# A change to a kernel

A Trainium2 kernel in raw Bass. Each change is traced through the code before it is run; then its result is given, and at the end why.

## The inputs

From the reference program:

~~~python
kernel_name = 'mk_conv_preact_d1_conv_nchw256_ec19a6'
_drawn_inputs = setup_inputs
def setup_inputs(seed: int = 0):
    np.random.seed(seed)
    _w = jnp.asarray
    def _rec_inputs():
        import jax
        import jax.numpy as jnp
        _gk = jax.random.key(seed)
        x = -0.0002422 + 1 * jax.random.normal(jax.random.fold_in(_gk, 1), (16, 256, 80, 80), jnp.float32)
        return x
    x = _rec_inputs()
    def _L0_conv_setup():
        import jax, jax.numpy as jnp
        import numpy as np
        NUM_HEADS = 8
        key = jax.random.key(seed)
        ks = jax.random.split(key, 6)
        B, C, H, W = (16, 256, 80, 80)
        N = H * W
        x = jax.random.normal(ks[0], (B, C, H, W), dtype=jnp.float32)
        qkv_w = jax.random.normal(ks[1], (3 * C, C), dtype=jnp.float32) * C ** (-0.5)
        qkv_b = jax.random.normal(ks[2], (3 * C,), dtype=jnp.float32) * 0.02
        pos_enc = jax.random.normal(ks[3], (1, N, C), dtype=jnp.float32) * 0.02
        proj_w = jax.random.normal(ks[4], (C, C), dtype=jnp.float32) * C ** (-0.5)
        proj_b = jax.random.normal(ks[5], (C,), dtype=jnp.float32) * 0.02
        return {'x': x, 'qkv_w': qkv_w, 'qkv_b': qkv_b, 'pos_enc': pos_enc, 'proj_w': proj_w, 'proj_b': proj_b}
    _L0_conv_all = _L0_conv_setup()
    _L0_conv_in = {k: v for k, v in _L0_conv_all.items() if k in ('qkv_w', 'qkv_b', 'pos_enc', 'proj_w', 'proj_b', )}
    del _L0_conv_all
    return {
        "x": x,
        "L0_conv_qkv_w": _L0_conv_in["qkv_w"],
        "L0_conv_qkv_b": _L0_conv_in["qkv_b"],
        "L0_conv_pos_enc": _L0_conv_in["pos_enc"],
        "L0_conv_proj_w": _L0_conv_in["proj_w"],
        "L0_conv_proj_b": _L0_conv_in["proj_b"],
    }
def setup_inputs(seed=0):
    import zlib
    import numpy as np
    out = dict(_drawn_inputs(seed))
    spreads = {}
    factors = {'L0_conv_pos_enc': 8.0, 'L0_conv_proj_b': 2.705}
    for name, (base, spread) in spreads.items():
        noise = np.random.default_rng([zlib.crc32(name.encode()), seed]).standard_normal(out[name].shape)
        drawn = base * np.exp(spread * noise) if base else spread * noise
        out[name] = jnp.asarray(drawn.astype(out[name].dtype))
    for name, factor in factors.items():
        out[name] = (out[name] * factor).astype(out[name].dtype)
    return out
~~~

## The kernel

This version passes the check below. Parts that the changes do not touch are left out, as marked.

~~~python
from contextlib import ExitStack
import numpy as np
import concourse.bass as bass
from concourse import mybir
B, C, H, W = 16, 256, 80, 80
N = H * W
HEADS = 8
HD = C // HEADS
P = 128
CC = C // P
GROUP = C // 32
BLK = 512
HALF = BLK // 2
TILES = HALF // P
NBLK = 1 + N // BLK
LAST = NBLK - 1
NHB = N // HALF
HPC = P // HD
# ... lines 19 to 23 left out
def build(nc, x, wqk_d, wv_d, pw_d, bq_d, bk_d, bv_d, pb_d, pos, ident_d, gavg_d, hmask_d, bmask_d, esel_d, posb_d, y):
# ... lines 25 to 30 left out
    with ctx:
        def sb(name, shape, dt=F32):
            return ctx.enter_context(nc.sbuf_tensor(name, shape, dt))
        def ps(name, shape):
            return ctx.enter_context(nc.psum_tensor(name, shape, F32))
        def sem(name):
            return ctx.enter_context(nc.semaphore(name))
# ... lines 38 to 43 left out
        posb = sb("posb", [P, 3, TILES * C])
        q = sb("q", [P, QSLOTS, CC, BLK])
        q_tail = sb("q_tail", [P, 2, CC, HALF])
        xn = sb("xn", [P, 2, CC, BLK])
        hl = sb("hl", [P, 4, 2, CC, BLK], F32R)
        hl_tail = sb("hl_tail", [P, 2, CC, HALF], F32R)
        xt = sb("xt", [P, 2, 2, TILES, C], F32R)
        kk = sb("kk", [P, 2, TILES, 2, C], F32R)
        kt = sb("kt", [P, 2, TILES * C])
        kacc = sb("kacc", [P, TILES, C])
        uhl = sb("uhl", [P, 2, CC, BLK], F32R)
        wqk = sb("wqk", [P, 2, CC, 2 * C], F32R)
# ... lines 56 to 58 left out
        zb = sb("zb", [P, 2, CC, BLK])
        zt = sb("zt", [P, 2, BLK])
        mhl = sb("mhl", [P, 2, CC, C], F32R)
        mt = sb("mt", [P, CC, C])
# ... lines 63 to 70 left out
        bq, bv, pb = (biases[:, i, :] for i in range(3))
# ... lines 72 to 76 left out
        gdev = sb("gdev", [P, CC])
        gvar = sb("gvar", [P, CC])
        gtmp = sb("gtmp", [P, CC])
# ... lines 80 to 95 stand in the diff
        xr_landed = [sem(f"xr_landed{i}") for i in range(4)]
        y_stored = [sem(f"y_stored{i}") for i in range(4)]
        pos_landed = [sem(f"pos_landed{i}") for i in range(3)]
        pos_stored = [sem(f"pos_stored{i}") for i in range(3)]
        pos_added = sem("pos_added")
# ... lines 101 to 114 left out
        xl_ready = sem("xl_ready")
        t_done = sem("t_done")
        k_done = sem("k_done")
        g_done = sem("g_done")
        q_done = sem("q_done")
        q_saved = sem("q_saved")
        xth_ready = sem("xth_ready")
        xtl_ready = sem("xtl_ready")
        kt_ready = sem("kt_ready")
        kr_ready = sem("kr_ready")
        kh_ready = sem("kh_ready")
        kl_ready = sem("kl_ready")
        ks_done = sem("ks_done")
# ... lines 128 to 131 left out
        gt_ready = sem("gt_ready")
# ... lines 133 to 135 left out
        m_sum = sem("m_sum")
        mh_ready = sem("mh_ready")
        ml_ready = sem("ml_ready")
        den_done = sem("den_done")
        zt_ready = sem("zt_ready")
        z_stored = [sem(f"z_stored{i}") for i in range(2)]
        zb_landed = [sem(f"zb_landed{i}") for i in range(2)]
        rc_ready = sem("rc_ready")
        u_ready = sem("u_ready")
        uh_ready = sem("uh_ready")
        ul_ready = sem("ul_ready")
        o_done = sem("o_done")
        out_ready = sem("out_ready")
        wqk_raw = xr[:, 0]
# ... lines 150 to 155 stand in the diff
            return bass.ds(t * BLK, size(t))
        def x_part(b, t):
            return x[b, :, :, tokens(t)].rearrange("c p n -> p c n")
# ... lines 159 to 175 left out
            return 16 if t == LAST else 16 * (t // 7 + 1)
        def res_of(n, t):
            return last_of(t) if n == B - 1 else xr_of(t)
# ... lines 179 to 184 stand in the diff
        def xn_of(n, t):
            return xn[:, (NBLK * n + t) % 2, :, 0:size(t)]
        def par(n, h):
            return (NHB * n + h) % 2
        def zb_of(n, t):
            return zb[:, (NBLK * n + t) % 2, :, 0:size(t)]
        def half_no(n, h):
            return NHB * n + h + 1
        def blk_no(n, t):
            return NBLK * n + t + 1
        def two_no(n, t, m):
            return CC * (NBLK * n + t) + m + 1
# ... lines 197 to 200 left out
        def pos_slot(n, h):
            return (NHB * n + h) % 3
        def pos_no(n, h):
            return 16 * ((NHB * n + h) // 3 + 1)
# ... lines 205 to 210 left out
        def wait(eng, s, v):
            if v > 0:
                eng.wait_ge(s, v)
        def first(n):
            return n == 0
        def has_out(n, t):
            return n > 1 or (n == 1 and t >= 3)
        def has_u(n, t):
            return n > 1 or (n == 1 and t >= 2)
# ... lines 220 to 223 left out
        def out_of(n, t):
            return back(n, t, 3)
        def u_of(n, t):
            return back(n, t, 2)
        def zb_at(n, t):
            return back(n, t, 1)
        def q_at(n, t):
            return (n, t - 2) if t >= 2 else (n - 1, t + NBLK - 2)
# ... lines 232 to 243 left out
        def _(sp):
# ... lines 245 to 251 left out
            def load_last(t):
                s = last_slot(t)
                if t in (4, 5, 6):
                    sp.wait_ge(y_stored[t - 4], landed3(B - 2, t + 5))
                elif 7 <= t < LAST:
                    sp.wait_ge(y_last[s], last_no(t) - 16)
                sp.dma_start(last_of(t), x_part(B - 1, t)).then_inc(x_last[s], 16)
# ... lines 259 to 267 left out
            def store_y(n, t):
                wait(sp, out_ready, two_no(n, t, CC - 1))
                sp.dma_start(y[n, :, :, tokens(t)].rearrange("c p n -> p c n"), xr_of(t)).then_inc(y_stored[slot3(t)], 16)
            def load_pos(n, h):
                if n == 1:
                    sp.wait_ge(pos_stored[h % 3], pos_no(0, h))
                src = pos if first(n) else posb_d
                sp.dma_start(posb[:, pos_slot(n, h), :], src[h, :, :]).then_inc(pos_landed[pos_slot(n, h)], 16)
            def next_pos(n, h):
                if first(n):
                    sp.wait_ge(pos_added, h + 1)
                    sp.dma_start(posb_d[h, :, :], posb[:, pos_slot(n, h), :]).then_inc(pos_stored[pos_slot(n, h)], 16)
                wait(sp, kt_ready, half_no(n, h) - 1)
                if first(n) and h > 0:
                    sp.wait_ge(pos_stored[(h - 1) % 3], pos_no(0, h - 1))
                elif n == 1 and h == 0:
                    sp.wait_ge(pos_stored[(NHB - 1) % 3], pos_no(0, NHB - 1))
                if h + 2 < NHB:
                    load_pos(n, h + 2)
                elif n + 1 < B:
                    load_pos(n + 1, h + 2 - NHB)
            def store_z(n, g):
                if n > 0:
                    t = 7 if g == 0 else LAST
# ... lines 292 to 306 stand in the diff
                    load_xs(n, s + 2)
                elif s < LAST and n + 1 < B:
                    load_xs(n + 1, s + 2 - LAST)
            def next_xa(n, t):
                wait(sp, xn_ready, blk_no(n, t))
                if t < LAST - 2:
                    load_xa(n, t + 2)
                elif t < LAST and n + 1 < B:
                    load_xa(n + 1, t + 2 - LAST)
            def step(n, t):
# ... lines 317 to 326 left out
                if n == B - 1 and t == 1:
                    sp.wait_ge(stats_done, NBLK * (B - 1))
                    for i in (0, 1, LAST):
                        load_last(i)
                if first(n) and t == 3:
                    load_xa(1, 0)
                    load_xa(1, 1)
                if t == 8 and not first(n):
                    wait(sp, xn_ready, NBLK * n)
                    load_xa(n, LAST)
                if not first(n) and t < LAST:
                    next_xa(n, t + 1)
                elif n + 1 < B and t == LAST:
# ... lines 340 to 346 stand in the diff
                    load_zb(n - 1, 0)
                if t == 5 and not first(n):
                    store_z(n - 1, 1)
# ... lines 350 to 352 left out
            for t in range(NBLK):
                if t >= 4:
                    sp.wait_ge(x_first[t % 4], 16 * (t // 4))
                sp.dma_start(q_of(0, t), x_part(0, t)).then_inc(x_first[t % 4], 16)
# ... lines 357 to 364 left out
            for dst, src in late:
                sp.dma_start(dst, src).then_inc(late_loaded, 16)
# ... lines 367 to 372 left out
                batch(n)
            load_xr(B - 2, LAST)
            load_zb(B - 2, LAST)
# ... lines 376 to 395 stand in the diff
            for s in range(3):
                sp.wait_ge(y_stored[s], 16 * (NBLK - 1) // 3 * (B - 1))
            sp.wait_ge(y_stored[3], 16 * (B - 1))
# ... lines 399 to 401 left out
        def _(pe):
            mm = nc.tensor.matmul
# ... lines 404 to 412 left out
            def transpose_and_k(n, h):
# ... lines 414 to 423 left out
                for i in range(TILES):
                    s = tok + i * P
                    terms = [(c, a, w) for c in range(CC) for a, w in ((0, 0), (0, 1), (1, 0))]
                    for j, (c, a, w) in enumerate(terms):
                        last = mm(psK[:, par(n, h), i * C:(i + 1) * C], hl_of(t)[:, a, c, s:s + P], wqk[:, w, c, C:2 * C],
                                  start=(j == 0), stop=(j == len(terms) - 1))
                last.then_inc(k_done, 1)
            def gram(n, h):
                if h == 0:
                    wait(pe, gt_ready, n)
                pe.wait_ge(xtl_ready, half_no(n, h))
                pe.wait_ge(kl_ready, half_no(n, h))
                hp = par(n, h)
                for i in range(TILES):
                    for c in range(CC):
                        mm(psG[:, c, :], xt[:, hp, 0, i, c * P:(c + 1) * P], kk[:, hp, i, :, :],
                           start=(h == 0 and i == 0), stop=False)
                        last = mm(psG[:, c, C:2 * C], xt[:, hp, 1, i, c * P:(c + 1) * P], kk[:, hp, i, 0, :],
# ... lines 442 to 451 stand in the diff
                pe.wait_ge(swin_ready, n + 1)
                pe.wait_ge(q_saved, two_no(n, 7 if g == 0 else LAST, CC - 1))
                blocks = range(8) if g == 0 else range(8, NBLK)
                for s in range(2):
                    for c in range(CC):
                        w = WIN - 8 * s - 4 * c
                        for j in range(4):
                            t = 8 * g + 4 * s + j
                            if t in blocks:
                                k = size(t)
                                final = t + 4 not in blocks and c == CC - 1
                                last = mm(bank[32 * j:32 * j + 32, 0:k], swin[:, c, w:w + 32], q_of(n, t)[:, c, :],
                                          start=(s == 0 and c == 0), stop=final)
# ... lines 465 to 470 stand in the diff
                for m in range(CC):
                    bank_free(m)
# ... lines 473 to 479 stand in the diff
                pe.wait_ge(ks_done, NHB * (n + 1))
                for c in range(CC):
                    for i in range(TILES):
                        last = mm(bank[:, c:c + 1], kacc[:, i, c * P:(c + 1) * P], ones,
                                  start=(i == 0), stop=(i == TILES - 1))
                last.then_inc(ksum_done, 1)
            def kv_product(n, bank):
                pe.wait_ge(ksc_ready, n + 1)
                pe.wait_ge(gt_ready, n + 1)
                for c in range(CC):
                    for i in range(CC):
                        last = mm(bank[:, c * P:(c + 1) * P], wv[:, i, c * P:(c + 1) * P], mt[:, i, c * P:(c + 1) * P],
                                  start=(i == 0), stop=(i == CC - 1))
                last.then_inc(kv_done, 1)
            def m_product(n, bank):
                pe.wait_ge(kvm_ready, n + 1)
                for c in range(CC):
                    last = mm(bank[:, c * C:(c + 1) * C], kvm[:, c, :], pw[:, c, :], start=True, stop=True)
                last.then_inc(m_done, 1)
            def query_a(n, t):
                qn, qt = q_at(n, t)
                wait(pe, q_saved, two_no(qn, qt, 0) - CC)
                if n > 0 and n < B and t in (1, 3):
                    pe.wait_ge(zt_ready, 2 * (n - 1) + (1 if t == 1 else 2))
                query(qn, qt, 0, 2)
            def query_b(n, t):
                qn, qt = q_at(n, t)
                if has_out(n, t):
                    on, ot = out_of(n, t)
                    pe.wait_ge(out_ready, two_no(on, ot, 0 if ot != LAST else CC - 1))
                else:
                    wait(pe, q_saved, two_no(qn, qt, 1) - CC)
                query(qn, qt, 1, 0)
            def out_step(n, t, u):
                on, ot = out_of(n, t)
                qn, qt = q_at(n, t)
                def bank_free(m):
                    if m == 0:
                        pe.wait_ge(q_saved, two_no(qn, qt, 0) - 1)
                    elif ot == 0:
                        pe.wait_ge(m_sum, on + 1)
                    elif ot != LAST:
                        pe.wait_ge(out_ready, two_no(on, ot, m) - CC)
                        if ot == LAST - 1 and n < B:
                            pe.wait_ge(kvm_ready, on + 2)
                        elif ot == 7 and on + 2 < B:
                            pe.wait_ge(gn_step, 10 * (on + 2) + 2)
                        elif ot == 8 and on + 2 < B:
                            pe.wait_ge(gn_step, 10 * (on + 2) + 5)
                output(on, ot, u, psX[:, 0:2], bank_free)
            def step(n, t):
                transpose_and_k(n, 2 * t)
                if t:
# ... lines 533 to 538 stand in the diff
                    out_step(n, t, uhl)
                if t < LAST:
                    transpose_and_k(n, 2 * t + 1)
                    if t == 0 and not first(n):
                        wait(pe, out_ready, two_no(n - 2, LAST - 2, CC - 1))
                        key_sums(n - 1, psX[:, 1])
                    gram(n, 2 * t)
                if has_q(n, t):
                    query_b(n, t)
                if t == 0 and not first(n):
                    kv_product(n - 1, psX[:, 1])
                    pe.wait_ge(q_saved, two_no(*q_at(n, t), 0))
# ... lines 551 to 559 left out
                if t in (9, 10) and n + 1 < B:
                    if not first(n):
                        on, ot = out_of(n, t)
                        pe.wait_ge(out_ready, two_no(on, ot, CC - 1))
# ... lines 564 to 570 left out
            def bias_product():
                pe.wait_ge(bvm_ready, 1)
                for c in range(CC):
# ... lines 574 to 605 stand in the diff
            pe.wait_ge(w_low, 1)
            for n in range(B):
# ... lines 608 to 610 left out
        def _(dve):
            v = nc.vector
            def gn_channels(n):
                dve.wait_ge(first_stats, NBLK)
                wait(dve, stats_done, NBLK * n)
                v.memset(landing[:], 0.0)
                for c in range(CC):
                    last = v.bn_aggr(mv[:, c, :], stats[:, c, :, :].rearrange("p t s -> p (t s)"))
# ... lines 619 to 631 left out
            def gn_rstd(n):
# ... lines 633 to 641 left out
                wait(dve, xn_ready, NBLK * n)
                v.tensor_tensor(rstd[:], grs[:], gdev[:], ALU.mult).then_inc(gn_step, 1)
                dve.wait_ge(gn_step, 10 * n + 10)
                v.scalar_tensor_tensor(out=nbias[:], in0=gmean[:], scalar=-1.0, in1=rstd[:],
                                       op0=ALU.mult, op1=ALU.mult).then_inc(gn_ready, 1)
            def block_stats(n, t):
# ... lines 648 to 650 left out
                for c in range(CC):
                    last = v.bn_stats(stats[:, c, t, :], xs_of(t)[:, c, :])
                last.then_inc(stats_done, 1)
# ... lines 654 to 668 stand in the diff
                hp = par(n, h)
                dve.wait_ge(kh_ready, half_no(n, h))
                v.scalar_tensor_tensor(out=kk[:, hp, :, 1, :], in0=psK[:, hp, :].rearrange("p (i n) -> p i n", i=TILES),
                                       scalar=0.0, in1=kk[:, hp, :, 0, :].bitcast(F32),
                                       op0=ALU.max, op1=ALU.subtract).then_inc(kl_ready, 1)
            def residual(n, t, banks):
                k = size(t)
                if n == B - 1:
                    dve.wait_ge(x_last[last_slot(t)], last_no(t))
                else:
                    dve.wait_ge(xr_landed[slot3(t)], landed3(n, t))
                for m in range(CC):
                    dve.wait_ge(o_done, two_no(n, t, CC - 1 if t == LAST else m))
                    src = banks[:, 0, m * HALF:m * HALF + k] if t == LAST else banks[:, m, 0:k]
                    xs_ = res_of(n, t)[:, m, :]
                    v.scalar_tensor_tensor(out=xs_, in0=src, scalar=pb[:, m:m + 1], in1=xs_,
                                           op0=ALU.add, op1=ALU.add).then_inc(out_ready, 1)
# ... lines 686 to 694 left out
            def kv_masked(n, bank):
                dve.wait_ge(kv_done, n + 1)
                kvt = bank[:, 0:CC * P].rearrange("p (c n) -> p c n", c=CC)
                for h in range(HPC):
                    d = slice(h * HD, (h + 1) * HD)
                    last = v.tensor_copy(kvm[d, :, d], kvt[d, :, d])
                last.then_inc(kvm_ready, 1)
            def m_total(n, bank):
                dve.wait_ge(m_done, n + 1)
                for c in range(CC):
                    last = v.scalar_tensor_tensor(out=mt[:, c, :], in0=bpb[:, c, :], scalar=ksc[:, c:c + 1],
                                                  in1=bank[:, c * C:(c + 1) * C], op0=ALU.mult, op1=ALU.add)
# ... lines 707 to 713 stand in the diff
                    v.reciprocal(zt[:, g, i * HALF:(i + 1) * HALF], zt[:, g, i * HALF:(i + 1) * HALF]).then_inc(rc_ready, 1)
            def step(n, t):
                junction = not first(n)
                if t == 1 and junction:
                    kv_masked(n - 1, psX[:, 1])
                x_low_t(n, 2 * t)
                key_add(n, 2 * t)
                if t == 1 and junction:
                    invert(n - 1, 0)
                if t == 2 and junction:
                    m_total(n - 1, psX[:, 1])
                for sn, s in stats_at(n, t):
                    block_stats(sn, s)
# ... lines 727 to 733 stand in the diff
                    invert(n - 1, 1, (t - 3,))
                if t < LAST:
                    x_low_t(n, 2 * t + 1)
                    key_add(n, 2 * t + 1)
                    if t == 0 and junction:
                        key_scale(n - 1, psX[:, 1])
# ... lines 740 to 753 left out
            def late_setup(t):
                if t == 2:
                    dve.wait_ge(late_loaded, 16 * 6)
                if t == 5:
                    for c in range(CC):
                        last = v.tensor_scalar(bvm[:, c, :], bmask, bv[:, c:c + 1], None, ALU.mult)
                    last.then_inc(bvm_ready, 1)
                if t == 7:
                    dve.wait_ge(bpb_done, 1)
                    v.tensor_copy(bpb[:].rearrange("p c n -> p (c n)"), psX[:, 1, :]).then_inc(setup_done, 1)
# ... lines 764 to 791 stand in the diff
            v.memset(swin[:], 0.0)
            def first_x(t):
                dve.wait_ge(x_first[t % 4], 16 * (t // 4 + 1))
                for c in range(CC):
                    last = v.bn_stats(stats[:, c, t, :], q_of(0, t)[:, c, :])
                last.then_inc(first_stats, 1)
# ... lines 798 to 807 left out
        def _(act):
            a = nc.scalar.activation
            def gn_root(n):
                act.wait_ge(gn_step, 10 * n + 5)
                a(gtmp[:], gvar[:], ACT.Sqrt).then_inc(gn_sqrt, 1)
            def normalise(n, t):
                src = q_of(0, t) if first(n) else xa_of(t)
                if not first(n):
                    act.wait_ge(xa_landed[slot2(t)], landed2(n - 1, t))
                act.wait_ge(gn_ready, n + 1)
                used = NHB * n + (2 * t - 2 if t else -1)
                wait(act, t_done, used)
                wait(act, xl_ready, used)
                for c in range(CC):
                    last = a(xn_of(n, t)[:, c, :], src[:, c, :], ACT.Identity,
                             bias=nbias[:, c:c + 1], scale=rstd[:, c:c + 1])
                last.then_inc(xn_ready, 1)
            def xn_high(n, t):
                if t == LAST:
                    wait(act, q_done, two_no(n - 1, LAST, 1))
                elif t >= 4:
                    act.wait_ge(q_done, two_no(n, t - 4, 1))
                else:
                    wait(act, q_done, two_no(n - 1, t + 8, 1))
                act.wait_ge(xn_ready, blk_no(n, t))
                a(hl_of(t)[:, 0, :, :], xn_of(n, t), ACT.Copy).then_inc(xh_ready, 1)
# ... lines 834 to 840 stand in the diff
                a(kk[:, par(n, h), :, 0, :], psK[:, par(n, h), :].rearrange("p (i n) -> p i n", i=TILES),
                  ACT.Relu).then_inc(kh_ready, 1)
            def key_keep(n, h):
                wait(act, ks_done, half_no(n, h) - 2)
# ... lines 845 to 854 stand in the diff
                a(u[:, 0, :, 0:size(t)], q_of(n, t), ACT.Copy).then_inc(uh_ready, 1)
            def u_step(n, t):
                un, ut = u_of(n, t)
                u_high(un, ut, uhl, two_no(un, ut, 1) - CC)
            def g_copy(n):
                act.wait_ge(g_done, NHB * (n + 1))
                wait(act, ml_ready, n)
                if first(n):
                    act.wait_ge(pos_added, NHB)
                a(mt[:], psG[:, :, C:2 * C], ACT.Copy).then_inc(gl_copied, 1)
            def z_plus(n, g, bank):
                act.wait_ge(den_done, 2 * n + g + 1)
                wait(act, z_stored[g], 16 * n)
                a(zt[:, g, :], bank, ACT.Identity, bias=zeps).then_inc(zt_ready, 1)
            def m_high(n):
# ... lines 870 to 930 stand in the diff
                batch(n)
            finish(B)
        @block.gpsimd
        def _(pool):
            g = nc.gpsimd
            def xn_low(n, t):
                pool.wait_ge(xh_ready, blk_no(n, t))
                for h in halves(t):
                    s = slice(h % 2 * HALF, h % 2 * HALF + HALF)
                    g.tensor_tensor(hl_of(t)[:, 1, :, s], xn_of(n, t)[:, :, s], hl_of(t)[:, 0, :, s],
                                    ALU.subtract).then_inc(xl_ready, 1)
            def key_sum(n, h):
                if h == 0:
                    return
                both = kacc[:].rearrange("p i n -> p (i n)")
                pool.wait_ge(kr_ready, half_no(n, h))
                if h == 1:
                    wait(pool, ksum_done, n)
                    g.tensor_tensor(both, kt[:, 0, :], kt[:, 1, :], ALU.add).then_inc(ks_done, 2)
# ... lines 950 to 955 stand in the diff
            def u_low(n, t, u):
# ... lines 957 to 986 stand in the diff
    x = np.ascontiguousarray(inputs["x"])
    qkv_w = np.asarray(inputs["L0_conv_qkv_w"])
# ... lines 989 to 992 left out
    same_head = (chan[:, None] // HD == chan[None, :] // HD)
    row = 32 * np.arange(CC)[None, :, None] + 4 * np.arange(GRP1)[:, None, None] + (chan // HD)[None, None, :]
# ... lines 995 to 1016 left out
    posb = nc.dram_tensor("pos_plus_bk", (NHB, P, TILES * C), f32, kind="Internal").ap()
# ... lines 1018 to 1021 left out
~~~

## The check

Each version is built for the chip and then run in the instruction-level simulator with its race detector on. The run must end, and the outputs must be finite and agree with the reference within bounds. A version can fail by a data race, a semaphore race, a deadlock, NaN or inf, wrong values, a read of memory that it has not written, or a refusal by the build. The simulator fills memory that was never written with NaN and refuses most reads of bytes that still belong to an earlier tile.

## Change 1, to the kernel above

~~~diff
--- before.py
+++ after.py
@@ -80,16 +80,19 @@
         grs = sb("grs", [P, CC])
         rstd = sb("rstd", [P, CC])
         nbias = sb("nbias", [P, CC])
-        psG = ps("psG", [P, CC, BLK])
-        psT = ps("psT", [P, BLK])
-        psK = ps("psK", [P, 2, BLK])
-        psX = ps("psX", [P, 3, BLK])
+        banks8 = ps("banks8", [P, 8, BLK])
+        psG = banks8[:, 0:2, :]
+        psX = banks8[:, 2:5, :]
+        psT = banks8[:, 5, :]
+        psK = banks8[:, 6:8, :]
+        pairs = (psK, banks8[:, 4:6, :])
         zd = nc.dram_tensor("z_rows", (2, P, BLK), F32, kind="Internal").ap()
         g_loaded = sem("g_loaded")
         w_loaded = sem("w_loaded")
         late_loaded = sem("late_loaded")
         x_last = [sem(f"x_last{i}") for i in range(8)]
         y_last = [sem(f"y_last{i}") for i in range(8)]
+        z_last = [sem(f"z_last{i}") for i in range(5)]
         x_first = [sem(f"x_first{i}") for i in range(4)]
         xs_landed = [sem(f"xs_landed{i}") for i in range(3)]
         xa_landed = [sem(f"xa_landed{i}") for i in range(3)]
@@ -150,6 +153,11 @@
         bmask = zt[:, 0, 0:P]
         bvm = zt[:, 1, 0:CC * P].rearrange("p (c n) -> p c n", c=CC)
         bk_b = mt
+        mhl_last = hl_tail[:]
+        u_last_of = [hl[:, 2], hl[:, 3], xt[:].rearrange("p a b i n -> p (a b i n)").rearrange("p (a c n) -> p a c n", a=2, c=CC),
+                     kk[:].rearrange("p a i b n -> p (a i b n)").rearrange("p (a c n) -> p a c n", a=2, c=CC),
+                     hl[:, 0], hl[:, 1], uhl[:]]
+        z_places = [xn[:, 0], xn[:, 1], kt[:], zb[:, 0], zb[:, 1]]
         def size(t):
             return HALF if t == LAST else BLK
         def tokens(t):
@@ -179,6 +187,8 @@
         def hl_of(t):
             return tail_or(hl_tail[:], hl, t, 4)
         def q_of(n, t):
+            if (n, t) == (B - 1, LAST - 1):
+                return posb[:, 0:CC]
             return q_tail[:, n % 2] if t == LAST else q[:, ((NBLK - 1) * n + t) % QSLOTS]
         def q_gone(n, t):
             return (n - 2, LAST) if t == LAST else divmod((NBLK - 1) * n + t - QSLOTS, NBLK - 1)
@@ -292,15 +302,29 @@
                     sp.wait_ge(zb_landed[(NBLK * (n - 1) + t) % 2], zb_no(n - 1, t))
                 sp.wait_ge(rc_ready, 4 * n + 2 * g + 2)
                 sp.dma_start(zd[g], zt[:, g, :]).then_inc(z_stored[g], 16)
+            def z_rows(t):
+                r = 32 * (t % 4) + 8 * (t % 8 // 4)
+                return zd[t // 8, r:r + 8, 0:size(t)].rearrange("(c h) n -> h c n", c=CC)
             def load_zb(n, t):
                 wait(sp, u_ready, blk_no(n, t) - 2)
                 sp.wait_ge(z_stored[t // 8], 16 * (n + 1))
-                k = size(t)
-                r = 32 * (t % 4) + 8 * (t % 8 // 4)
-                rows = zd[t // 8, r:r + 8, 0:k].rearrange("(c h) n -> h c n", c=CC)
                 for h in range(HPC):
-                    sp.dma_start(zb_of(n, t)[32 * h:32 * h + 32], rows[h].partition_broadcast(HD)).then_inc(
+                    sp.dma_start(zb_of(n, t)[32 * h:32 * h + 32], z_rows(t)[h].partition_broadcast(HD)).then_inc(
                         zb_landed[(NBLK * n + t) % 2], 16)
+            def load_z_last(t):
+                if t == 0:
+                    sp.wait_ge(t_done, half_no(B - 1, 2 * LAST))
+                    sp.wait_ge(xl_ready, half_no(B - 1, 2 * LAST))
+                elif t == 2:
+                    sp.wait_ge(ks_done, NHB * B)
+                elif t == 3:
+                    sp.wait_ge(u_ready, blk_no(B - 2, LAST))
+                elif t >= 5:
+                    sp.wait_ge(u_ready, blk_no(B - 1, t - 5))
+                sp.wait_ge(z_stored[t // 8], 16 * B)
+                for h in range(HPC):
+                    sp.dma_start(z_places[t % 5][32 * h:32 * h + 32, :, 0:size(t)], z_rows(t)[h].partition_broadcast(HD)).then_inc(
+                        z_last[t % 5], 16)
             def next_xs(n, s):
                 wait(sp, stats_done, blk_no(n - 1, s))
                 if s < LAST - 2:
@@ -340,7 +364,7 @@
                     next_xa(n + 1, 0)
                 if t < LAST:
                     next_pos(n, 2 * t + 1)
-                if has_out(n, t):
+                if has_out(n, t) and (n, t) != (B - 1, LAST):
                     store_y(*out_of(n, t))
                 if t == 1 and not first(n):
                     store_z(n - 1, 0)
@@ -376,20 +400,22 @@
             for t in (2, 3):
                 sp.wait_ge(xn_ready, blk_no(B - 1, t + 8))
                 load_last(t)
+            store_z(B - 1, 0)
+            for t in range(5):
+                load_z_last(t)
+            store_y(B - 2, LAST - 3)
             store_y(B - 2, LAST - 2)
+            store_z(B - 1, 1)
             load_last(4)
-            store_z(B - 1, 0)
-            load_zb(B - 1, 0)
-            load_zb(B - 1, 1)
+            load_last(5)
             store_y(B - 2, LAST - 1)
-            load_last(5)
+            load_z_last(5)
+            load_last(6)
             store_y(B - 2, LAST)
-            load_last(6)
+            load_z_last(6)
             for t in range(NBLK):
-                if t + 2 == 8:
-                    store_z(B - 1, 1)
-                if t + 2 < NBLK:
-                    load_zb(B - 1, t + 2)
+                if t + 7 < NBLK:
+                    load_z_last(t + 7)
                 store_last(t)
                 if 7 <= t + 5 < LAST:
                     load_last(t + 5)
@@ -442,10 +468,11 @@
                                   start=False, stop=(h == NHB - 1 and i == TILES - 1))
                 last.then_inc(g_done, 1)
             def query(n, t, m, bank):
-                k = size(t)
+                query_to(n, t, m, psX[:, bank, 0:size(t)])
+            def query_to(n, t, m, dst):
                 terms = [(c, a, w) for c in range(CC) for w, a in ((0, 0), (0, 1), (1, 0))]
                 for j, (c, a, w) in enumerate(terms):
-                    last = mm(psX[:, bank, 0:k], wqk[:, w, c, m * P:(m + 1) * P], hl_of(t)[:, a, c, :],
+                    last = mm(dst, wqk[:, w, c, m * P:(m + 1) * P], hl_of(t)[:, a, c, :],
                               start=(j == 0), stop=(j == len(terms) - 1))
                 last.then_inc(q_done, 1)
             def denominators(n, g, bank):
@@ -465,6 +492,7 @@
                 last.then_inc(den_done, 1)
             def output(n, t, u, banks, bank_free):
                 k = size(t)
+                mw = mhl_last if n == B - 1 else mhl
                 pe.wait_ge(ul_ready, blk_no(n, t))
                 if t == 0:
                     pe.wait_ge(ml_ready, n + 1)
@@ -473,7 +501,7 @@
                     dst = banks[:, 0, m * HALF:m * HALF + k] if t == LAST else banks[:, m, 0:k]
                     terms = [(0, 0, 0), (0, 1, 0), (1, 0, 0), (1, 1, 0), (0, 0, 1), (1, 0, 1)]
                     for j, (c, w, a) in enumerate(terms):
-                        last = mm(dst, mhl[:, w, c, m * P:(m + 1) * P], u[:, a, c, 0:k],
+                        last = mm(dst, mw[:, w, c, m * P:(m + 1) * P], u[:, a, c, 0:k],
                                   start=(j == 0), stop=(j == len(terms) - 1))
                     last.then_inc(o_done, 1)
             def key_sums(n, bank):
@@ -533,6 +561,8 @@
                     gram(n, 2 * t - 1)
                 elif not first(n):
                     gram(n - 1, NHB - 1)
+                if (n, t) == (B - 1, LAST):
+                    return
                 if has_q(n, t):
                     query_a(n, t)
                 if has_out(n, t):
@@ -574,32 +604,41 @@
                     last = mm(psX[:, 1, c * C:(c + 1) * C], bvm[:, c, :], pw[:, c, :], start=True, stop=True)
                 last.then_inc(bpb_done, 1)
             def finish(n):
-                u = [hl[:, 1], hl[:, 2], uhl]
-                query_a(n, 0)
+                q2, q1, q0 = LAST - 2, LAST - 1, LAST
+                def free(s, v):
+                    return lambda: pe.wait_ge(s, v)
+                def out_left(t, u, free0, free1):
+                    output(n - 2, t, u, psX[:, 0:2], lambda m: (free0, free1)[m]())
+                pe.wait_ge(q_saved, two_no(n - 1, q2 - 1, 0))
+                query(n - 1, q2, 0, 2)
                 gram(n - 1, NHB - 1)
+                pe.wait_ge(q_saved, two_no(n - 1, q2 - 1, 1))
+                query(n - 1, q2, 1, 0)
                 key_sums(n - 1, psT)
-                out_step(n, 0, uhl)
-                denominators(n - 1, 0, psK[:, 0])
-                query_b(n, 0)
+                pe.wait_ge(q_saved, two_no(n - 1, q2, 0))
+                query(n - 1, q1, 0, 2)
+                pe.wait_ge(kr_ready, NHB * n)
+                denominators(n - 1, 0, psK[:, 0, :])
+                query_to(n - 1, q1, 1, psK[:, 1, :])
+                pe.wait_ge(q_saved, two_no(n - 1, q1, 0))
+                for m in range(CC):
+                    query_to(n - 1, q0, m, psX[:, 2, m * HALF:(m + 1) * HALF])
+                out_left(q2 - 1, uhl, free(q_saved, two_no(n - 1, q2, 1)), free(out_ready, two_no(n - 2, q2 - 2, 1)))
                 kv_product(n - 1, psT)
-                query_a(n, 1)
-                out_step(n, 1, uhl)
+                denominators(n - 1, 1, psK[:, 1, :])
+                out_left(q2, hl[:, 0], free(out_ready, two_no(n - 2, q2 - 1, 0)), free(out_ready, two_no(n - 2, q2 - 1, 1)))
                 m_product(n - 1, psT)
-                query_b(n, 1)
-                denominators(n - 1, 1, psK[:, 1])
-                def tail_free(m):
-                    if m == 0:
-                        pe.wait_ge(q_saved, two_no(n - 1, LAST, 1))
-                output(n - 2, LAST, uhl, psX[:, 0:2], tail_free)
+                out_left(q1, hl[:, 1], free(out_ready, two_no(n - 2, q2, 0)), free(out_ready, two_no(n - 2, q2, 1)))
+                out_left(q0, uhl, free(out_ready, two_no(n - 2, q1, 0)), lambda: None)
                 for t in range(NBLK):
                     def bank_free(m):
                         if t == 0 and m == 0:
-                            pe.wait_ge(out_ready, two_no(n - 2, LAST, 1))
-                        elif t == 0:
-                            pe.wait_ge(out_ready, two_no(n - 2, LAST - 1, 1))
+                            pe.wait_ge(gt_ready, n)
+                        elif t == 1:
+                            pe.wait_ge(out_ready, two_no(n - 2, LAST, 1) if m == 0 else two_no(n - 2, q1, 1))
                         elif t > 1:
                             pe.wait_ge(out_ready, two_no(n - 1, t - 2, m))
-                    output(n - 1, t, u[t % 3], psG if t % 2 else psX[:, 0:2], bank_free)
+                    output(n - 1, t, u_last_of[t % 7], psX[:, 0:2] if t % 2 else psG, bank_free)
             gn_group_mean(0)
             gn_group_var(0)
             pe.wait_ge(w_loaded, 16 * 5)
@@ -654,15 +693,14 @@
             def x_low_t(n, h):
                 hp = par(n, h)
                 dve.wait_ge(xth_ready, half_no(n, h))
-                v.tensor_tensor(xt[:, hp, 1, :, :].rearrange("p i n -> p (i n)"), psT[:],
+                v.tensor_tensor(xt[:, hp, 1, :, :].rearrange("p i n -> p (i n)"), psT,
                                 xt[:, hp, 0, :, :].rearrange("p i n -> p (i n)"), ALU.subtract).then_inc(xtl_ready, 1)
             def key_add(n, h):
                 s = pos_slot(n, h)
-                dve.wait_ge(pos_landed[s], pos_no(n, h))
                 if first(n):
-                    both = posb[:, s, :].rearrange("p (i n) -> p i n", i=TILES)
-                    v.tensor_tensor(both, both, bk_b[:], ALU.add).then_inc(pos_added, 1)
                     dve.wait_ge(pos_added, h + 1)
+                else:
+                    dve.wait_ge(pos_landed[s], pos_no(n, h))
                 dve.wait_ge(k_done, half_no(n, h))
                 v.tensor_tensor(psK[:, par(n, h), :], psK[:, par(n, h), :], posb[:, s, :], ALU.add).then_inc(kt_ready, 1)
             def key_low(n, h):
@@ -707,7 +745,8 @@
                 last.then_inc(m_sum, 1)
             def m_low(n):
                 dve.wait_ge(mh_ready, n + 1)
-                v.tensor_tensor(mhl[:, 1, :, :], mt[:], mhl[:, 0, :, :], ALU.subtract).then_inc(ml_ready, 1)
+                mw = mhl_last if n == B - 1 else mhl
+                v.tensor_tensor(mw[:, 1, :, :], mt[:], mw[:, 0, :, :], ALU.subtract).then_inc(ml_ready, 1)
             def invert(n, g, parts=(0, 1)):
                 dve.wait_ge(zt_ready, 2 * n + g + 1)
                 for i in parts:
@@ -727,7 +766,7 @@
                 key_low(n, 2 * t)
                 if t == 0 and junction:
                     g_total(n - 1)
-                if has_out(n, t):
+                if has_out(n, t) and (n, t) != (B - 1, LAST):
                     on, ot = out_of(n, t)
                     residual(on, ot, psX[:, 0:2])
                 if t in (3, 4) and junction:
@@ -764,28 +803,29 @@
             def batch(n):
                 for t in range(NBLK):
                     step(n, t)
-            def u_low(n, t, u):
+            def u_low(n, t):
                 dve.wait_ge(uh_ready, blk_no(n, t))
-                v.tensor_tensor(u[:, 1, :, 0:size(t)], psK[:, :, 0:size(t)], u[:, 0, :, 0:size(t)],
+                u = u_last_of[t % 7]
+                v.tensor_tensor(u[:, 1, :, 0:size(t)], pairs[t % 2][:, :, 0:size(t)], u[:, 0, :, 0:size(t)],
                                 ALU.subtract).then_inc(ul_ready, 1)
             def finish(n):
-                u = [hl[:, 1], hl[:, 2], uhl]
                 key_scale(n - 1, psT)
                 g_total(n - 1)
+                invert(n - 1, 0)
+                residual(n - 2, LAST - 3, psX[:, 0:2])
+                kv_masked(n - 1, psT)
+                invert(n - 1, 1)
                 residual(n - 2, LAST - 2, psX[:, 0:2])
-                invert(n - 1, 0)
-                kv_masked(n - 1, psT)
-                residual(n - 2, LAST - 1, psX[:, 0:2])
                 m_total(n - 1, psT)
                 m_low(n - 1)
-                invert(n - 1, 1)
+                residual(n - 2, LAST - 1, psX[:, 0:2])
+                u_low(n - 1, 0)
                 residual(n - 2, LAST, psX[:, 0:2])
-                u_low(n - 1, 0, u[0])
-                u_low(n - 1, 1, u[1])
+                u_low(n - 1, 1)
                 for t in range(NBLK):
-                    residual(n - 1, t, psG if t % 2 else psX[:, 0:2])
                     if t + 2 < NBLK:
-                        u_low(n - 1, t + 2, u[(t + 2) % 3])
+                        u_low(n - 1, t + 2)
+                    residual(n - 1, t, psX[:, 0:2] if t % 2 else psG)
             v.memset(ones, 1.0)
             v.memset(zeps, Z_EPS)
             v.memset(kvm[:], 0.0)
@@ -834,7 +874,7 @@
             def x_high_t(n, h):
                 act.wait_ge(t_done, half_no(n, h))
                 wait(act, g_done, half_no(n, h) - 2)
-                a(xt[:, par(n, h), 0, :, :].rearrange("p i n -> p (i n)"), psT[:], ACT.Copy).then_inc(xth_ready, 1)
+                a(xt[:, par(n, h), 0, :, :].rearrange("p i n -> p (i n)"), psT, ACT.Copy).then_inc(xth_ready, 1)
             def key_high(n, h):
                 wait(act, g_done, half_no(n, h) - 2)
                 act.wait_ge(kt_ready, half_no(n, h))
@@ -845,10 +885,15 @@
                 act.wait_ge(kl_ready, half_no(n, h))
                 a(kt[:, par(n, h), :], psK[:, par(n, h), :], ACT.Relu).then_inc(kr_ready, 1)
             def save_q(n, t, m, bank):
+                save_from(n, t, m, psX[:, bank, 0:size(t)])
+            def save_from(n, t, m, src):
                 if m == 0:
-                    wait(act, ul_ready, blk_no(*q_gone(n, t)))
+                    if (n, t) == (B - 1, LAST - 1):
+                        act.wait_ge(kt_ready, NHB * B)
+                    else:
+                        wait(act, ul_ready, blk_no(*q_gone(n, t)))
                 act.wait_ge(q_done, two_no(n, t, m))
-                a(q_of(n, t)[:, m, :], psX[:, bank, 0:size(t)], ACT.Relu, bias=bq[:, m:m + 1]).then_inc(q_saved, 1)
+                a(q_of(n, t)[:, m, :], src, ACT.Relu, bias=bq[:, m:m + 1]).then_inc(q_saved, 1)
             def u_high(n, t, u, used):
                 act.wait_ge(u_ready, blk_no(n, t))
                 wait(act, o_done, used)
@@ -870,61 +915,88 @@
                 act.wait_ge(m_sum, n + 1)
                 wait(act, o_done, CC * NBLK * n)
                 a(mhl[:, 0, :, :], mt[:], ACT.Copy).then_inc(mh_ready, 1)
+            def m_high_last():
+                act.wait_ge(m_sum, B)
+                act.wait_ge(q_done, two_no(B - 1, LAST, 1))
+                a(mhl_last[:, 0, :, :], mt[:], ACT.Copy).then_inc(mh_ready, 1)
             def step(n, t):
                 if t in (1, 3) and not first(n):
                     z_plus(n - 1, t // 2, psX[:, 2])
                 x_high_t(n, 2 * t)
                 if t == 0 and not first(n):
                     g_copy(n - 1)
+                if t == LAST and n + 1 < B:
+                    normalise(n + 1, 0)
+                    xn_high(n + 1, 0)
                 key_high(n, 2 * t)
                 if has_q(n, t):
                     save_q(*q_at(n, t), 0, 2)
                 key_keep(n, 2 * t)
-                nxt = (n, t + 1) if t < LAST else (n + 1, 0)
-                if nxt[0] < B:
-                    normalise(*nxt)
-                    xn_high(*nxt)
+                if (n, t) == (B - 1, LAST):
+                    return
+                if t < LAST:
+                    normalise(n, t + 1)
+                    xn_high(n, t + 1)
                 if t == 2 and not first(n):
                     m_high(n - 1)
                 if t < LAST:
                     x_high_t(n, 2 * t + 1)
-                if has_u(n, t):
-                    u_step(n, t)
-                if t < LAST:
                     key_high(n, 2 * t + 1)
                     key_keep(n, 2 * t + 1)
                 if has_q(n, t):
                     save_q(*q_at(n, t), 1, 0)
+                if has_u(n, t):
+                    u_step(n, t)
                 if t == 10 and n + 1 < B:
                     gn_root(n + 1)
             def batch(n):
                 for t in range(NBLK):
                     step(n, t)
             def finish(n):
-                u = [hl[:, 1], hl[:, 2], uhl]
+                q2, q1, q0 = LAST - 2, LAST - 1, LAST
+                def u_left(t, u, s, v):
+                    act.wait_ge(s, v)
+                    act.wait_ge(u_ready, blk_no(n - 2, t))
+                    a(u[:, 0, :, 0:size(t)], q_of(n - 2, t), ACT.Copy).then_inc(uh_ready, 1)
                 def u_last(t):
                     act.wait_ge(u_ready, blk_no(n - 1, t))
-                    if t > 0:
-                        act.wait_ge(ul_ready, blk_no(n - 1, t - 1))
+                    if t == 0:
+                        act.wait_ge(zt_ready, 2 * n)
+                    elif t == 1:
+                        act.wait_ge(m_sum, n)
+                        act.wait_ge(q_saved, two_no(n - 1, q0, 1))
                     else:
-                        act.wait_ge(zt_ready, 2 * n)
-                    a(psK[:, :, 0:size(t)], q_of(n - 1, t), ACT.Copy)
-                    u_high(n - 1, t, u[t % 3], two_no(n - 1, t - 3, 1) if t >= 2 else 0)
-                save_q(*q_at(n, 0), 0, 2)
+                        act.wait_ge(ul_ready, blk_no(n - 1, t - 2))
+                    a(pairs[t % 2][:, :, 0:size(t)], q_of(n - 1, t), ACT.Copy)
+                    if t == 0:
+                        act.wait_ge(q_done, two_no(n - 1, q2, 1))
+                    elif t == 1:
+                        act.wait_ge(q_done, two_no(n - 1, q1, 1))
+                    elif t in (2, 3):
+                        act.wait_ge(g_done, NHB * n)
+                    elif t < 7:
+                        act.wait_ge(o_done, two_no(n - 2, t + 6, 1))
+                    else:
+                        act.wait_ge(o_done, two_no(n - 1, t - 7, 1))
+                    a(u_last_of[t % 7][:, 0, :, 0:size(t)], q_of(n - 1, t), ACT.Copy).then_inc(uh_ready, 1)
                 g_copy(n - 1)
-                u_step(n, 0)
-                z_plus(n - 1, 0, psK[:, 0])
-                save_q(*q_at(n, 0), 1, 0)
-                save_q(*q_at(n, 1), 0, 2)
-                u_step(n, 1)
-                save_q(*q_at(n, 1), 1, 0)
-                m_high(n - 1)
-                z_plus(n - 1, 1, psK[:, 1])
+                save_q(n - 1, q2, 1, 0)
+                save_q(n - 1, q1, 0, 2)
+                z_plus(n - 1, 0, psK[:, 0, :])
+                save_from(n - 1, q1, 1, psK[:, 1, :])
+                act.wait_ge(q_done, two_no(n - 1, q0, 1))
+                for m in range(CC):
+                    save_from(n - 1, q0, m, psX[:, 2, m * HALF:(m + 1) * HALF])
+                u_left(q2, hl[:, 0], q_done, two_no(n - 1, 8, 1))
+                u_left(q1, hl[:, 1], q_done, two_no(n - 1, 9, 1))
+                z_plus(n - 1, 1, psK[:, 1, :])
+                u_left(q0, uhl, o_done, two_no(n - 2, q2 - 1, 1))
+                m_high_last()
                 for t in range(NBLK):
                     u_last(t)
+            gn_root(0)
             act.wait_ge(w_loaded, 16 * 5)
             a(wqk[:, 0, :, :], wqk_raw, ACT.Copy).then_inc(w_high, 1)
-            gn_root(0)
             normalise(0, 0)
             xn_high(0, 0)
             for n in range(B):
@@ -950,6 +1022,14 @@
                 else:
                     wait(pool, ks_done, half_no(n, h) - 1)
                     g.tensor_tensor(both, both, kt[:, par(n, h), :], ALU.add).then_inc(ks_done, 1)
+            def pos_add(h):
+                s = pos_slot(0, h)
+                both = posb[:, s, :].rearrange("p (i n) -> p i n", i=TILES)
+                pool.wait_ge(pos_landed[s], pos_no(0, h))
+                g.tensor_tensor(both, both, bk_b[:], ALU.add).then_inc(pos_added, 1)
+            def scale_last(t):
+                pool.wait_ge(z_last[t % 5], 16 * HPC * (t // 5 + 1))
+                g.tensor_tensor(q_of(B - 1, t), q_of(B - 1, t), z_places[t % 5][:, :, 0:size(t)], ALU.mult).then_inc(u_ready, 1)
             def scale(n, t):
                 pool.wait_ge(zb_landed[(NBLK * n + t) % 2], zb_no(n, t))
                 g.tensor_tensor(q_of(n, t), q_of(n, t), zb_of(n, t), ALU.mult).then_inc(u_ready, 1)
@@ -957,30 +1037,37 @@
                 pool.wait_ge(uh_ready, blk_no(n, t))
                 g.tensor_tensor(u[:, 1, :, 0:size(t)], q_of(n, t), u[:, 0, :, 0:size(t)], ALU.subtract).then_inc(ul_ready, 1)
             def step(n, t):
-                if has_u(n, t):
-                    scale(*u_of(n, t))
+                if has_out(n, t):
+                    u_low(*out_of(n, t), uhl)
                 key_sum(n, 2 * t)
                 if t < LAST:
                     xn_low(n, t + 1)
                 elif n + 1 < B:
                     xn_low(n + 1, 0)
                 if has_u(n, t):
-                    u_low(*u_of(n, t), uhl)
+                    scale(*u_of(n, t))
+                if first(n) and t < LAST:
+                    pos_add(2 * t + 2)
                 if t < LAST:
                     key_sum(n, 2 * t + 1)
+                if first(n) and t < LAST - 1:
+                    pos_add(2 * t + 3)
             def batch(n):
                 for t in range(NBLK):
                     step(n, t)
             pool.wait_ge(w_high, 1)
             g.tensor_tensor(wqk[:, 1, :, :], wqk_raw, wqk[:, 0, :, :], ALU.subtract).then_inc(w_low, 1)
+            pos_add(0)
             xn_low(0, 0)
+            pos_add(1)
             for n in range(B):
                 batch(n)
             for t in (LAST - 1, LAST):
                 scale(B - 2, t)
-                u_low(B - 2, t, uhl)
+            for t, u in ((LAST - 2, hl[:, 0]), (LAST - 1, hl[:, 1]), (LAST, uhl)):
+                u_low(B - 2, t, u)
             for t in range(NBLK):
-                scale(B - 1, t)
+                scale_last(t)
 def kernel(**inputs):
     import concourse.bacc as bacc
     from concourse.bass_utils import run_bass_kernel_spmd
~~~

### Trace

1. Hunks, in order.
- PSUM: `psG`, `psT`, `psK`, `psX` become views of `banks8`: banks 0-1, 5, 6-7, 2-4. `pairs` is (6,7) and (4,5). Five `z_last` semaphores are added.
- Aliases: `mhl_last` on `hl_tail`; `u_last_of` on hl, xt, kk, uhl; `z_places` on xn, kt, zb.
- `q_of(15, 11)` moves to posb slots 0-1.
- SP: `load_z_last`, `store_y(14, 9)` moved to the tail, tail reordered.
- PE: `query_to`, early return at (15, 12), new `finish`.
- DVE: `key_add` loses its add; `m_low`, `u_low` and `finish` change.
- ACT: step reordered, `normalise(n+1, 0)` earlier, new `finish`, `gn_root(0)` earlier.
- Pool: `pos_add`, `scale_last`, `u_low` one step later.

2. Shapes. NBLK = 13, LAST = 12, NHB = 25, CC = 2. xt and kk hold 2·2·2·256 = 2048 elements per partition, equal to a=2, c=2, n=512. kt is [P, 2, 512], as is `posb[:, 0:CC]`. `hl_tail` is [P, 2, 2, 256], the shape of mhl. Eight banks fill PSUM exactly, as 2+1+2+3 did. SBUF does not grow.

3. Does Pool's add cover every half? `pos_add(0)` and `(1)` run first; step t adds 2t+2 for t<12 and 2t+3 for t<11: halves 2..24 in order, 25 increments. `g_copy(0)` waits `pos_added` 25, so mt, which is `bk_b`, is not overwritten early. Half h+2 is loaded by `next_pos(0, h)`, behind `kt_ready` ≥ h and the store of h-1, so the slot is free. `pos_add(2t+2)` needs `kt_ready` 2t, which comes from DVE step t-1 and needs `pos_added` 2t, incremented before Pool step t. No cycle appears.

4. Is bk in mt when Pool reads it? The load is not printed. Old DVE needed it at half 0, before `late_loaded` is waited at t = 2, so it is not among the late loads. Pool waits `w_high`, which follows `w_loaded` 80 and, with `gn_root(0)` now first, the group-norm chain too. Both early load groups are plausibly covered; the printed lines cannot settle more.

5. Can later `u_low` jam the q slots? At (1, 3) Pool's first instruction is `u_low(0, 0)`, needing `uh_ready` from the end of ACT step (1, 2). QSLOTS is not printed. With 12, save (1, 0) would have needed `ul_ready` of (0, 0) before ACT's `u_step` even in the old order, so it is at least 13. With 13, save (1, 1), in ACT step 3, needs block (0, 0); that is available. PE's `out_step(1, 3)` needs the same value, and ACT's next write of uhl waits its `o_done`. Closed.

6. ACT at t = LAST runs `normalise(n+1, 0)` before `key_high(n, 24)`. It needs `t_done` and `xl_ready` through half 23 and `gn_ready` n+2. DVE's `gn_rstd(n+1)` waits `xn_ready` 13(n+1), whose last increment is ACT step 11. If DVE called it after `key_low(n, 24)`, there would be a cycle. The call site is in omitted lines; the PE waits on `gn_step` at out blocks 7 and 8 put the chain in steps 9-11. No printed line makes the cycle.

7. Last batch hand-off. ACT step (15, 12) still runs `save_q(15, 10, 0)` and then returns; PE returns before `query_a`, and `finish` issues query (10, m0) to bank 2 of psX. They match. Query (10, m1) to psX bank 0 waits `q_saved` of (9, m1), itself after out (14, 8) m0 was evacuated. Query (11, m1) goes to psK bank 1 after `kr_ready` 400. Query 12 fills both halves of psX bank 2 after (11, m0) is saved, and ACT waits for m1 before reading either. `denominators(1)` enters psK bank 1 after `q_saved(12, 1)`.

8. posb as q(15, 11): ACT waits `kt_ready` 400, the last reader of posb. PE and Pool use `q_of`, so every reader sees the same place.

9. z places. t=0,1: `t_done` and `xl_ready` 400 free xn. t=2: `ks_done` per batch is 2+23 = 25, so 400 frees kt. t=3,4: `u_ready(14, 12)` frees zb, and SP's order carries it to t=4. t≥5 waits `u_ready(15, t-5)`. Each load adds 4·16 = 64, and `scale_last` waits 64·(t//5+1): t=0 gives 64, t=7 gives 128, t=12 gives 192.

10. `ul_ready` has two writers: Pool for (14, 10..12), DVE for batch 15. Can DVE's (15, 0) count as (14, 12)? DVE waits `uh_ready(15, 0)`, which ACT raises after `u_ready(15, 0)`, from Pool's `scale_last(0)`, issued after `u_low(14, 12)`. The Trainium skill, on the GPSIMD page, says Pool's cores may run ahead into the next instruction, but completion gates the semaphore and each core finishes its own share in order; the later completion therefore implies the earlier one. Closed.

11. u buffers. hl[2] and hl[3] wait for queries 10 and 11; xt and kk for `g_done` 400; hl[0], hl[1], uhl for `o_done` of (14, 10), (14, 11), (14, 12); t≥7 for `o_done(15, t-7)`. `u_left` into hl[0], hl[1] waits queries 8, 9. `mhl_last` is written after query (12, 1), and PE's first read waits `ml_ready` 16.

12. PSUM pairs. u 0 into banks 6,7 waits `zt_ready` 32, both z reads. u 1 into 4,5 waits `m_sum` 16 (psT read) and `q_saved(12, 1)`. Later ones wait `ul_ready` two back. Outputs: t=0 into psG after `gt_ready` 16; t=1 into banks 2,3 after `out_ready` (14, 12, 1) and (14, 11, 1); then two back. The Trainium skill's PSUM page makes access by two engines to one bank and quadrant at once an error; every bank here has a wait between owners.

13. Cycle test of the tail. DVE: `invert(0)` needs den 0; residual 9; `kv_masked`; `invert(1)` needs den 1, behind `kv_product`, and ACT's `u_left(10)`, `(11)`, which need only Pool scales of batch 14. SP's `store_y(10)` follows `invert(1)`. `m_low` needs `m_high_last`, behind `o_done(14, 9)`. `u_low(15, 0)` needs SP's z load 0, issued before `store_y(14, 9)`. `load_last(4..6)` each follow the SP store of 9, 10, 11. In the loop, `u_low(9)` needs `o_done(15, 2)`, freed by residual 0. No cycle.

14. Forecast: no printed line yields a fault. The riskiest new access is DVE's and Pool's shared use of `ul_ready`, closed by `pool` order before `scale_last(0)`. Remaining doubt sits in the omitted bk load and the site of `gn_rstd`. A pass is expected.

Verdict before the run: it passes the check (chance of passing: 77 in 100).

### Result

The version passed the check.

## Why change 1 passed

A near version failed with a data race:

~~~text
PsumBankConflict: PSUM bank conflict (core 0): Activation READ(banks8) and the earlier PE WRITE(banks8) both use PSUM bank 4, partitions 0-31, and nothing orders them: the earlier instruction is PE instruction #14982 and engine Activation is only synchronized with PE instructions through #14976.
Prior Instruction I-22688 :  PE Matmult out=[dt.float32@banks8_set+2304:[[4096, 128], [1, 256]]] in=[dt.float32r@hl_tail_set+256:[[1024, 128], [1, 256]], dt.float32r@wqk_set+1664:[[2048, 128], [1, 128]]] start_tensor_calc=False stop_tensor_calc=True tile_size=(128, 128) tile_position=(0, 0)  update:S[q_done]++1
[cut]
~~~

From that version to this one:

~~~diff
--- before.py
+++ after.py
@@ -985,4 +985,5 @@
                 z_plus(n - 1, 0, psK[:, 0, :])
                 save_from(n - 1, q1, 1, psK[:, 1, :])
+                act.wait_ge(q_done, two_no(n - 1, q0, 1))
                 for m in range(CC):
                     save_from(n - 1, q0, m, psX[:, 2, m * HALF:(m + 1) * HALF])
~~~

The easiest place to break is query 12 in PE's `finish`. `query_to(n - 1, q0, m, psX[:, 2, m * HALF:(m + 1) * HALF])` puts both output halves in one bank: `psX[:, 2]` is bank 4 of `banks8`. `save_from` waits only for its own m: `q_done` 415 for m=0. At that value ACT may read columns 0-255 while PE still writes columns 256-511 of the same bank. The columns are disjoint, but the skill's PSUM page makes an ACT read and a PE write a collision when they meet in one bank and quadrant, whatever the columns.

`act.wait_ge(q_done, two_no(n - 1, q0, 1))` waits for 2·(195+12)+2 = 416 before either read, so PE is finished with the bank.

The near version lacks only this line. Its message names bank 4 and PE's write at `banks8_set+2304`, which is 4·512+256, the m=1 half. Its operands, `hl_tail_set+256` and `wqk_set+1664` (1024+512+128), are the last of the six m=1 terms. ACT was ordered through #14976, six instructions before #14982: the end of m=0. Message and skill page agree on the rule. The collision on a chip: not run.

The trace in hindsight. The forecast was right. Step 7 decided it: "ACT waits for m1 before reading either" is exactly the line the near version lacks, though step 14 named the shared `ul_ready` as riskiest instead. Step 13 is false in "need only Pool scales of batch 14": `u_left(10)` and `u_left(11)` also wait `q_done` for (15, 8, 1) and (15, 9, 1), 408 and 410. Those queries come earlier on PE, so no cycle follows. Steps 4, 5 and 6 leaned on left-out lines: the bk load, QSLOTS, the call site of `gn_rstd`. The pass settles these doubts for the simulator only.

To carry over. When a change packs two matmul outputs into halves of one PSUM bank, check that the first read by another engine waits for the last write to the whole bank, not for its own half, unless the later write itself waits for that read.
